# A change to a kernel

A Trainium2 kernel in raw Bass. Each change is traced through the code before it is run; then its result is given, and at the end why.

## The inputs

From the reference program:

~~~python
kernel_name = 'mk_conv_preact_d2_conv_nchw512_r4_0ec2b3'
~~~

The reference program's inputs, by name, type and shape:

~~~text
x: float32 [8, 128, 16, 16]
L0_conv_w_qkv: float32 [384, 128]
L0_conv_w_gate: float32 [4, 128]
L0_conv_b_gate: float32 [4]
L1_conv_W_qkv: float32 [128, 128]
L1_conv_b_qkv: float32 [128]
L1_conv_W_proj: float32 [128, 128]
L1_conv_b_proj: float32 [128]
~~~

## The kernel

This version passes the check below. Parts that the changes do not touch are left out, as marked.

~~~python
from contextlib import ExitStack
import concourse.bass as bass
from concourse import mybir
P = 128
B, H, W = 8, 16, 16
N = H * W
DIL = (1, 2, 4, 8)
ND = len(DIL)
CD = P // ND
HEADS = 2
HD = CD // HEADS
KK = 9
PHASES = 2
SLOTS = B // PHASES
QP = N // 4
QR = H // 4
# ... lines 17 to 19 left out
PAD = [d if d < 4 else 0 for d in DIL]
ROWS = [H + 2 * p for p in PAD]
# ... lines 22 to 25 left out
GB = 2
GROUPS = B // GB
NORM_ON_ACT = (4, 1, 3, 5, 7)
X_PIECES = ((0,), (2,), (4,), (6,), (1, 3), (5, 7))
NORMS_ON_DVE = ((2, 0), (3, 0), (3, 1))
NORMS_ON_ACT = ((0, 0), (0, 1), (1, 0), (1, 1), (2, 1))
PT_ON_DVE = ((2, 0), (2, 1))
PT_ON_ACT = ((0, 0), (0, 1), (1, 0), (1, 1), (3, 0), (3, 1))
# ... lines 34 to 39 stand in the diff
ACT = mybir.ActivationFunctionType
AX = mybir.AxisListType
W_QKV, W_GATE, W_1T, W_PT, W_B1, W_BP, W_BG, W_END = 0, 384, 388, 516, 644, 645, 646, 650
C_ID, C_GRP, C_RED, C_DIL, C_END = 0, 128, 256, 384, 388
def columns(d, ci):
    co = (ci - 1) * d
    return max(0, -co), min(W, W - co), co
def pieces(s):
    d = DIL[s]
    if PAD[s]:
        return [(3, 0, 1, 0, 0, 0, d, H)]
    return [(1, 1, 0, 0, 0, 0, 0, H), (2, 0, 2, d, -d, 0, d, H - d)]
# ... lines 52 to 58 left out
    after = [None, None, 0, 1, None, 3, 4, 6]
    return [(t, a, f) for (t, a), f in zip(pairs, after)]
ADDS = len(additions(0))
ADD_NEEDS = (1, 2, 2, 2, 3, 3, 3, 3)
# ... lines 63 to 67 left out
def view(t, offset, dims, p0=0, parts=P):
    step = t[:].ap[0][0]
    return bass.AP(t, p0 * step + offset, [[step, parts]] + [list(x) for x in dims if x[1] > 1])
def build(nc, x, wpack, consts, selc, out):
    with ExitStack() as ctx:
        def sb(name, shape, dtype=F32):
            return ctx.enter_context(nc.sbuf_tensor(name, shape, dtype))
        def sem(name):
            return ctx.enter_context(nc.semaphore(name))
        xt = sb("xt", [P, B, N])
# ... lines 78 to 84 stand in the diff
        qk = [sb(f"qk{s}", [P, KK, N]) for s in range(ND)]
        pv = [sb(f"pv{s}", [P, KK, N]) for s in range(ND)]
        acc = sb("acc", [P, PHASES, ND, N])
        shifted = sb("shifted", [P, KK, QP])
        prob = sb("prob", [P, PHASES, KK, QP])
        smax = sb("smax", [P, QP])
        ssum = sb("ssum", [P, QP])
# ... lines 92 to 110 left out
        signs = sb("signs", [P, 2])
        gtwo = sb("gtwo", [P, PHASES, ND // 2])
        gsum = sb("gsum", [P, PHASES])
        grec = sb("grec", [P, PHASES])
# ... lines 115 to 121 stand in the diff
        aex = sb("aex", [P, GROUPS, GB, HD1])
        asum = sb("asum", [P, GROUPS, GB])
# ... lines 124 to 139 stand in the diff
        red_loaded = sem("red_loaded")
        id_loaded = sem("id_loaded")
        grp_loaded = sem("grp_loaded")
        sel_zeroed = sem("sel_zeroed")
# ... lines 144 to 154 left out
        xn_ready = sem("xn_ready")
        xn_act_ready = sem("xn_act_ready")
        pexp_ready = sem("pexp_ready")
        glog_ready = sem("glog_ready")
        gate_ready = sem("gate_ready")
        gshift_ready = sem("gshift_ready")
        gexp_ready = sem("gexp_ready")
# ... lines 162 to 173 stand in the diff
        last_added = sem("last_added")
        restored = sem("restored")
        xn1_act_ready = sem("xn1_act_ready")
        xn1_ready = sem("xn1_ready")
# ... lines 178 to 192 left out
        ident = cs[:, C_ID:C_ID + P]
        def group(g):
            first = PHASES * GB * (g % 2) + g // 2
# ... lines 196 to 205 stand in the diff
        def piece_of(b):
            return [b in piece for piece in X_PIECES].index(True)
        LAST_UNIT = ND - 1
        def of_phase(ph):
            return slice(ph, B, PHASES)
        def operands(ph, s, n, target, slot):
            ci, ri = divmod(slot, 3)
            c0, c1, _ = columns(DIL[s], ci)
            r0, r1 = valid_rows(s, ri)
# ... lines 215 to 219 left out
        block = ctx.enter_context(nc.Block())
        @block.sync
        def _(sp):
            xv = x.rearrange("b c n -> c b n")
            for i in (0, 2):
                bs = x_slice(i)
                sp.dma_start(xt[:, bs, :], xv[:, bs, :]).then_inc(x_loaded[i], 16)
            sp.dma_start(cs[:, C_GRP:C_GRP + P], consts[:, C_GRP:C_GRP + P]).then_inc(grp_loaded, 16)
            sp.dma_start(wp[:, 0:W_1T], wpack[:, 0:W_1T]).then_inc(w_loaded, 16)
            for i in (4, 5):
                bs = x_slice(i)
                sp.dma_start(xt[:, bs, :], xv[:, bs, :]).then_inc(x_loaded[i], 16)
            sp.wait_ge(sum_ready, SLOTS + 2)
            sp.dma_start(cs[:, C_RED:C_END], consts[:, C_RED:C_END]).then_inc(red_loaded, 16)
            sp.dma_start(wp[:, W_1T:W_END], wpack[:, W_1T:W_END]).then_inc(rest_loaded, 16)
            sp.dma_start(cs[:, C_ID:C_ID + P], consts[:, C_ID:C_ID + P]).then_inc(id_loaded, 16)
# ... lines 236 to 241 stand in the diff
                sp.dma_start(out[b], x1[:, b, :]).then_inc(out_stored, 16)
            sp.wait_ge(out_stored, 16 * B)
        @block.gpsimd
        def _(pool):
            for cell, value in ((mhalf, -0.5), (minus, -1.0), (per_n, 1.0 / N)):
                nc.gpsimd.memset(cell[:], value).then_inc(cells_set, 1)
            nc.gpsimd.memset(sel[:], 0.0).then_inc(sel_zeroed, 1)
            for s in range(ND):
                if PAD[s]:
                    for t in (k[s], v[s]):
                        for r in (0, PAD[s] + H):
                            last = nc.gpsimd.memset(t[:, :, r:r + PAD[s], :], 0.0)
            last.then_inc(halo_zeroed, 1)
# ... lines 255 to 263 left out
            for ph in range(PHASES):
# ... lines 265 to 267 left out
                nc.gpsimd.tensor_tensor(nbias[:, bs], gst[:, bs, 0], rstd[:, bs], ALU.mult).then_inc(nbias_ready, 1)
            pool.wait_ge(nbias_ready, PHASES)
            link(nc.gpsimd.tensor_tensor(pooled[:], sums[:, :, 0], view(per_n, 0, [[0, B]]), ALU.mult))
            link(nc.gpsimd.tensor_tensor(pooled[:], pooled[:], rstd[:], ALU.mult))
            link(nc.gpsimd.tensor_tensor(pooled[:], pooled[:], nbias[:], ALU.add))
            for ph in range(PHASES):
# ... lines 274 to 279 stand in the diff
            link(nc.gpsimd.tensor_tensor(gtwo[:], gex[:, :, 0:2], gex[:, :, 2:4], ALU.add))
            link(nc.gpsimd.tensor_tensor(gsum[:], gtwo[:, :, 0], gtwo[:, :, 1], ALU.add))
            link(nc.gpsimd.tensor_tensor(grec[:], gsum[:], view(minus, 0, [[0, PHASES]]), ALU.pow))
# ... lines 283 to 288 stand in the diff
                    for n, (target, slot, after) in enumerate(additions(s)):
                        chunk = 12 * ph + 3 * s + ADD_NEEDS[n]
                        if n == 0 or ADD_NEEDS[n] > ADD_NEEDS[n - 1]:
                            pool.wait_ge(pv_ready, chunk)
                        if after is not None:
                            pool.wait_ge(added, base + after + 1)
                        o, a, b = operands(ph, s, n, target, slot)
# ... lines 296 to 303 left out
        def _(act):
# ... lines 305 to 310 left out
            def square_sum(n):
# ... lines 312 to 314 left out
                nc.scalar.activation(xn1[:, b // GB, b % GB, :], xt[:, b, :], ACT.Square,
                                     accum_out=sums[:, b, 1:2]).then_inc(square_ready, 1)
            def first_norm(b):
                act.wait_ge(nbias_ready, b % PHASES + 1)
                nc.scalar.activation(xn[:, b, :], xt[:, b, :], ACT.Identity, bias=nbias[:, b:b + 1],
                                     scale=rstd[:, b:b + 1]).then_inc(xn_act_ready, 1)
            def copy_tile(n):
# ... lines 322 to 329 stand in the diff
                    dst = (k, v)[kind - 1][s][:, ph, PAD[s]:PAD[s] + H, :]
                    nc.scalar.copy(dst, src.rearrange("p (r c) -> p r c", c=W)).then_inc(proj_copied, 1)
            def gate_exp():
                act.wait_ge(gshift_ready, 1)
                nc.scalar.activation(gex[:], gsh[:], ACT.Exp).then_inc(gexp_ready, 1)
# ... lines 335 to 338 left out
            def squares(g):
                for i in range(GB):
                    b = batch(g, i)
                    act.wait_ge(sum_ready, B + GB * g + i + 1)
# ... lines 343 to 349 left out
            def copy_projection(g, i):
                act.wait_ge(p1_ready, GB * g + i + 1)
                nc.scalar.activation(p1[:, g, i, :], ps[:, BANK[g] + i, 0:N], ACT.Identity,
                                     bias=wp[:, W_B1:W_B1 + 1]).then_inc(p1_copied, 1)
            def copy_pT(g, i):
                act.wait_ge(pT_ready, GB * g + i + 1)
                nc.scalar.copy(pT[:, g, 2 * i:2 * i + 2, :].rearrange("p a n -> p (a n)"),
                               ps[:, BANK[g] + i, 0:N]).then_inc(pT_copied, 1)
# ... lines 358 to 360 left out
            def copy_fused(g, i):
                act.wait_ge(mT_ready, GB * g + i + 1)
                nc.scalar.copy(mT[:, g, i, :], ps[:, BANK[g] + i, 0:P]).then_inc(mT_copied, 1)
            for n in range(5):
                square_sum(n)
            first_norm(4)
            for n in range(5, 7):
# ... lines 368 to 389 stand in the diff
            squares(1)
            for i in range(2):
                norm(0, i)
# ... lines 393 to 421 left out
        def _(dve):
# ... lines 423 to 440 left out
            def norm_bias(n, bs):
                dve.wait_ge(rstd_ready, n + 1)
                nc.vector.tensor_tensor(nbias[:, bs], gst[:, bs, 0], rstd[:, bs], ALU.mult).then_inc(nbias_ready, 1)
# ... lines 444 to 454 left out
            def first_norm(b):
                dve.wait_ge(rstd_ready, b % PHASES + 1)
                nc.vector.tensor_scalar(xn[:, b, :], xt[:, b, :], gst[:, b, 0:1], rstd[:, b:b + 1],
                                        ALU.add, ALU.mult).then_inc(xn_ready, 1)
            def gate_shift():
                dve.wait_ge(glog_ready, 1)
                dve.wait_ge(rest_loaded, 16)
                link(nc.vector.tensor_tensor(glog[:], ps[:, ST, 32:32 + PHASES * ND].rearrange("p (h s) -> p h s", s=ND),
                                             view(wp, W_BG, [[0, PHASES], [1, ND]]), ALU.add))
                link(nc.vector.tensor_reduce(gmax[:], glog[:], AX.X, ALU.max))
                nc.vector.tensor_tensor(gsh[:], glog[:], view(gmax, 0, [[1, PHASES], [0, ND]]),
# ... lines 466 to 483 stand in the diff
            def softmax_shift(ph):
                dve.wait_ge(scores_ready, ND * (ph + 1))
                link(nc.vector.tensor_reduce(smax[:], view(ps, 512 * SC[ph], [[1, QP], [256, 3], [QP, 3]]), AX.XY, ALU.max))
                if ph:
                    dve.wait_ge(exp_ready, ph)
                nc.vector.tensor_tensor(shifted[:].rearrange("p (c r) n -> p c r n", r=3),
                                        view(ps, 512 * SC[ph], [[256, 3], [QP, 3], [1, QP]]),
                                        view(smax, 0, [[0, 3], [0, 3], [1, QP]]), ALU.subtract).then_inc(shift_ready, 1)
            def softmax_divide(ph):
                dve.wait_ge(exp_ready, ph + 1)
                link(nc.vector.tensor_reduce(ssum[:], view(ps, 512 * SC[ph], [[1, QP], [QP, KK]]), AX.X, ALU.add))
                link(nc.vector.reciprocal(srec[:], ssum[:]))
                dve.wait_ge(gate_ready, 1)
                nc.vector.scalar_tensor_tensor(out=prob[:, ph, :, :], in0=view(ps, 512 * SC[ph], [[QP, KK], [1, QP]]),
                                               scalar=gate[:, ph:ph + 1], in1=view(srec, 0, [[0, KK], [1, QP]]),
# ... lines 499 to 508 stand in the diff
                nc_ = c1 - c0
                for n, ri, dri, r0, dr, a0, da, rows in pieces(s):
# ... lines 511 to 519 stand in the diff
                for n, (target, slot, after) in enumerate(additions(s)):
                    if n == 0 or ADD_NEEDS[n] > ADD_NEEDS[n - 1]:
                        dve.wait_ge(pv_ready, 12 * ph + 3 * s + ADD_NEEDS[n])
                    if after is not None:
                        dve.wait_ge(dve_added, done + after + 1)
                    o, a, b = operands(ph, s, n, target, slot)
                    nc.vector.tensor_tensor(o, a, b, ALU.add).then_inc(dve_added, 1)
            def add_last_column():
                s, middle = LAST_UNIT, 7
                dve.wait_ge(pv_ready, 12 * PHASES)
                for n, ri in enumerate((0, 2)):
                    r0, r1 = valid_rows(s, ri)
                    c0, c1, _ = columns(DIL[s], 2)
# ... lines 533 to 536 left out
            def first_residual(g):
                for i in range(GB):
                    dve.wait_ge(restored, GB * g + i + 1)
                    b = batch(g, i)
                    nc.vector.scalar_tensor_tensor(out=x1[:, b, :], in0=ps[:, BANK[g] + i, 0:N], scalar=1.0,
                                                   in1=xt[:, b, :], op0=ALU.mult, op1=ALU.add,
                                                   accum_out=sums1[:, b, 0:1]).then_inc(sum_ready, 1)
# ... lines 544 to 549 left out
            def attention_divide(g):
# ... lines 551 to 553 left out
                nc.vector.tensor_tensor(anorm[:, g], aex[:, g], view(arec, GB * g, [[1, GB], [0, HD1]]),
                                        ALU.mult).then_inc(anorm_ready, 1)
            def copy_pT(g, i):
                dve.wait_ge(pT_ready, GB * g + i + 1)
                nc.vector.tensor_copy(pT[:, g, 2 * i:2 * i + 2, :].rearrange("p a n -> p (a n)"),
                                      ps[:, BANK[g] + i, 0:N]).then_inc(pT_dve_copied, 1)
            def copy_fused(g, i):
                dve.wait_ge(mT_ready, GB * g + i + 1)
                nc.vector.tensor_copy(mT[:, g, i, :], ps[:, BANK[g] + i, 0:P]).then_inc(mT_dve_copied, 1)
            def second_residual(g, i):
                dve.wait_ge(fin_ready, GB * g + i + 1)
# ... lines 565 to 568 left out
            def norm(g, i):
                b = batch(g, i)
                dve.wait_ge(nbias_ready, PHASES + g + 1)
                nc.vector.tensor_scalar(xn1[:, g, i, :], x1[:, b, :], rstd[:, b:b + 1], nbias[:, b:b + 1],
                                        ALU.mult, ALU.add).then_inc(xn1_ready, 1)
# ... lines 574 to 581 left out
            multiply_qk(0, 0, 0)
            first_variance(1)
            for i in range(1, 3):
# ... lines 585 to 640 stand in the diff
            attention_divide(0)
            first_residual(2)
            first_residual(3)
# ... lines 644 to 668 left out
        def _(pe):
            def mm(o, w, m, start=True, stop=True):
                return nc.tensor.matmul(o, w, m, start=start, stop=stop)
            def keep_clock(n, bank=IDLE_BANK):
                for _ in range(n):
                    mm(ps[:, bank, 0:P], xt[:, 0, 0:P], xt[:, 0, 0:P])
            def first_stats(ph):
                if ph == 0:
                    pe.wait_ge(grp_loaded, 16)
                else:
                    pe.wait_ge(var_ready, ph)
                pe.wait_ge(sum_ready, SLOTS * (ph + 1))
# ... lines 681 to 709 stand in the diff
                for ph in range(PHASES):
                    last = mm(ps[:, ST, 32 + ND * ph:32 + ND * ph + ND], pexp[:, ph, :], wp[:, W_GATE:W_GATE + ND])
# ... lines 712 to 722 stand in the diff
                    for j in range(4):
                        i0, i1 = row_offsets(s, j)
                        def dims(offset, slot):
                            if s == 0:
                                return [[offset, n], [slot, 3], [1, QP]]
                            return [[slot, i1 - i0], [W, QR], [1, c1 - c0]]
                        o = view(ps, 512 * SC[ph] + 256 * ci + QP * i0 + c0, dims(256, QP), 32 * j, 32)
                        m = view(qk[s], (3 * ci + i0) * N + QP * j + c0, dims(3 * N, N))
                        last = mm(o, w, m, start=(s == 0), stop=(s == ND - 1 and ci > 0))
# ... lines 732 to 745 stand in the diff
                    dims = lambda slot, row: [[slot, i1 - i0], [row, QR], [1, c1 - c0]]
                    o = view(ps, 1024 * (c % 2) + 64 * QR * j + W * i0 + c0, dims(W, 64))
                    half = 64 * (j // 2)
                    m = view(prob, (ph * KK + 3 * ci + i0) * QP + c0, dims(QP, W), half, 64)
                    last = mm(o, sel[half:half + 64, j % 2, s, :], m)
                last.then_inc(spread_ready, 1)
# ... lines 752 to 760 stand in the diff
                                  ident[:, 32 * (GB * g + i):32 * (GB * g + i) + 32], acc[:, 0, s, :])
                    last.then_inc(restored, 1)
            def sum_second():
                def tile(s, t, first, r0=0, r1=H, c0=0, c1=W, start=False, stop=False):
                    dims = [[W, r1 - r0], [1, c1 - c0]]
                    at = r0 * W + c0
                    for j in range(SLOTS):
                        rows = slice(32 * j, 32 * j + 32)
                        last = mm(view(ps, 512 * (BANK[2] + j) + at, dims, 32 * s, 32), ident[rows, rows],
                                  view(t, first + at, dims, 32 * j, 32), start=start, stop=stop)
                        if stop and s == LAST_UNIT:
                            last.then_inc(restored, 1)
                pe.wait_ge(pv_ready, 12 * PHASES)
# ... lines 774 to 778 left out
                for slot in (3, 5, 1, 0, 2, 7):
                    ci, ri = divmod(slot, 3)
# ... lines 781 to 783 left out
            def group_stats(g):
                pe.wait_ge(sum_ready, B + GB * (g + 1))
                pe.wait_ge(square_ready, B + GB * (g + 1))
                mm(ps[:, BANK[g], 0:2 * GB].rearrange("p (i t) -> p i t", t=2), cs[:, C_GRP:C_GRP + P],
                   sums1[:, group(g), :]).then_inc(gstats_ready, 1)
            def project_second(g, i):
                if (g, i) in NORMS_ON_DVE:
                    pe.wait_ge(xn1_ready, NORMS_ON_DVE.index((g, i)) + 1)
                else:
                    pe.wait_ge(xn1_act_ready, NORMS_ON_ACT.index((g, i)) + 1)
                pe.wait_ge(rest_loaded, 16)
                mm(ps[:, BANK[g] + i, 0:N], wp[:, W_1T:W_1T + P], xn1[:, g, i, :]).then_inc(p1_ready, 1)
            def transpose(g, i):
                pe.wait_ge(p1_copied, GB * g + i + 1)
                for t in range(2):
                    last = nc.tensor.transpose(ps[:, BANK[g] + i, P * t:P * t + P],
                                               p1[:, g, i, P * t:P * t + P], ident)
                last.then_inc(pT_ready, 1)
            def attention(g):
                for i in range(GB):
                    if (g, i) in PT_ON_DVE:
                        pe.wait_ge(pT_dve_copied, PT_ON_DVE.index((g, i)) + 1)
                    else:
                        pe.wait_ge(pT_copied, PT_ON_ACT.index((g, i)) + 1)
                    for t in range(2):
                        for h in range(H1):
                            w = pT[:, g, 2 * i + t, HD1 * h:HD1 * h + HD1]
                            last = mm(ps[32 * h:32 * h + 32, BANK[g] + i, 0:HD1], w, w,
                                      start=(t == 0), stop=(t == 1))
                last.then_inc(att_ready, 1)
            def fuse(g, i):
                pe.wait_ge(anorm_ready, g + 1)
                for h in range(H1):
                    rows = slice(HD1 * h, HD1 * h + HD1)
                    last = mm(ps[rows, BANK[g] + i, 0:P], anorm[rows, g, i, :], wp[rows, W_PT:W_PT + P])
                last.then_inc(mT_ready, 1)
            def finish(g, i):
                if (g, i) in MT_ON_DVE:
                    pe.wait_ge(mT_dve_copied, MT_ON_DVE.index((g, i)) + 1)
                else:
                    pe.wait_ge(mT_copied, MT_ON_ACT.index((g, i)) + 1)
                mm(ps[:, BANK[g] + i, 0:N], mT[:, g, i, :], p1[:, g, i, :]).then_inc(fin_ready, 1)
            pe.wait_ge(x_loaded[0], 16)
# ... lines 827 to 895 stand in the diff
            attention(1)
            sum_second()
            for i in range(2):
                fuse(0, i)
            pe.wait_ge(ashift_ready, 2)
            keep_clock(2, BANK[1] + 1)
# ... lines 902 to 929 left out
def kernel(**inputs):
# ... lines 931 to 939 left out
    p = np.arange(P)
    score = np.arange(32)
    head_of = 2 * (p // CD) + p % CD // HD
    reduce_ = np.zeros((P, ND, 32), np.float32)
    for s in range(ND):
        reduce_[p, s, 8 * s + head_of] = 1
# ... lines 946 to 953 stand in the diff
              "selc_dram": selc}
    nc = bacc.Bacc("TRN2", target_bir_lowering=False, num_devices=1)
    args = [nc.dram_tensor(n, a.shape, mybir.dt.from_np(a.dtype), kind="ExternalInput").ap() for n, a in arrays.items()]
    out = nc.dram_tensor("out_dram", (B, P, N), F32, kind="ExternalOutput").ap()
# ... lines 958 to 960 left out
~~~

## The check

Each version is built for the chip and then run in the instruction-level simulator with its race detector on. The run must end, and the outputs must be finite and agree with the reference within bounds. A version can fail by a data race, a semaphore race, a deadlock, NaN or inf, wrong values, a read of memory that it has not written, or a refusal by the build. The simulator fills memory that was never written with NaN and refuses most reads of bytes that still belong to an earlier tile.

## Change 1, to the kernel above

~~~diff
--- before.py
+++ after.py
@@ -34,6 +34,7 @@
 MT_ON_DVE = ((0, 0), (3, 1))
 MT_ON_ACT = ((0, 1), (1, 0), (1, 1), (2, 0), (2, 1), (3, 0))
 POOL_SUMS = (ND, 2)
+PE_UNITS = 2
 RSQRT_AFTER = ((1, 0, 4), (1, 1, 0))
 F32 = mybir.dt.float32
 ALU = mybir.AluOpType
@@ -78,7 +79,7 @@
         xn = sb("xn", [P, B, N])
         wp = sb("wp", [P, W_END])
         cs = sb("cs", [P, C_END])
-        sel = sb("sel", [P, 2, ND, P])
+        sel = sb("sel", [P, 2, PE_UNITS, P])
         q = sb("q", [P, ND, PHASES, N])
         k = [sb(f"k{s}", [P, PHASES, ROWS[s], W]) for s in range(ND)]
         v = [sb(f"v{s}", [P, PHASES, ROWS[s], W]) for s in range(ND)]
@@ -115,7 +116,8 @@
         gsel = sb("gsel", [P, PHASES])
         gate = sb("gate", [P, PHASES])
         x1 = sb("x1", [P, B, N])
-        xn1 = sb("xn1", [P, GROUPS, GB, N])
+        late = sb("late", [P, ND - PE_UNITS, KK * N])
+        xn1 = late[:, 0, 0:B * N].rearrange("p (g i n) -> p g i n", g=GROUPS, i=GB)
         pT = sb("pT", [P, GROUPS, GB * 2, P])
         amax = sb("amax", [P, GROUPS, GB])
         ash = sb("ash", [P, GROUPS, GB, HD1])
@@ -124,16 +126,21 @@
         arec = sb("arec", [P, GROUPS, GB])
         anorm = sb("anorm", [P, GROUPS, GB, HD1])
         mT = sb("mT", [P, GROUPS, GB, P])
-        p1 = sb("p1", [P, GROUPS, GB, N])
+        p1 = late[:, 1, 0:B * N].rearrange("p (g i n) -> p g i n", g=GROUPS, i=GB)
         ps = ctx.enter_context(nc.psum_tensor("ps", [P, 8, 512], F32))
         SC = (4, 6)
         ST = 7
-        PROJ_BANKS = (0, 1, 2, 3, 6)
+        PROJ_BANKS = (0, 1, 6)
         IDLE_BANK = 5
-        BANK = (4, 6, 0, 2)
-        Q_IN_PSUM = [(0, 0, 0)] + [(0, s, PHASES - 1) for s in range(2, ND)]
-        def q_columns(s):
-            return 512 * SC[0] + N * (s % 2) if s else 512 * IDLE_BANK
+        BANK = (0, 2, 4, 6)
+        HALF = 512 // 2
+        Q_AT = {(0, 0): 512 * 5, (0, 1): 512 * 2, (0, 2): 512 * 3, (1, 0): 512 * 2, (1, 1): 512 * 3}
+        V_AT = {2: 512 * 5 + HALF, 3: 512 * 7 + HALF}
+        VALUE_BANK = 4
+        DVE_PRODUCTS = list(Q_AT)
+        POOL_PRODUCTS = [(0, 3), (1, 2), (1, 3)]
+        SUM_ORDER = [(0, s) for s in range(ND)] + [(1, 0), (1, 2), (1, 1), (1, 3)]
+        DMA_SPREADS = [(ph, s) for ph in range(PHASES) for s in range(PE_UNITS, ND)]
         x_loaded = [sem(f"x_loaded{i}") for i in range(len(X_PIECES))]
         w_loaded = sem("w_loaded")
         rest_loaded = sem("rest_loaded")
@@ -162,12 +169,15 @@
         proj_ready = sem("proj_ready")
         proj_copied = sem("proj_copied")
         q_ready = sem("q_ready")
+        v_ready = sem("v_ready")
         qk_ready = sem("qk_ready")
+        pool_qk_ready = sem("pool_qk_ready")
         scores_ready = sem("scores_ready")
         shift_ready = sem("shift_ready")
         exp_ready = sem("exp_ready")
         prob_ready = sem("prob_ready")
         spread_ready = sem("spread_ready")
+        spread_loaded = {unit: sem(f"spread_loaded{unit[0]}{unit[1]}") for unit in DMA_SPREADS}
         pv_ready = sem("pv_ready")
         added = sem("added")
         dve_added = sem("dve_added")
@@ -196,10 +206,28 @@
             return slice(first, first + PHASES * (GB - 1) + 1, PHASES)
         def batch(g, i):
             return group(g).start + PHASES * i
-        tiles = []
-        for ph in range(PHASES):
-            tiles += [(kind, s, ph) for s in range(ND) for kind in (0, 1) if (kind, s, ph) not in Q_IN_PSUM]
-            tiles += [(2, s, ph) for s in range(ND)]
+        tiles = [(1, s, 0) for s in range(ND)] + [(0, 3, 0), (1, 0, 1), (1, 2, 1), (0, 2, 1), (1, 3, 1), (0, 3, 1), (1, 1, 1)]
+        tiles += [(2, s, ph) for ph in range(PHASES) for s in range(PE_UNITS)]
+        def copied_by(kind, s, ph):
+            return tiles.index((kind, s, ph)) + 1
+        def copy_source(n):
+            kind, s, ph = tiles[n]
+            if kind == 2 and ph:
+                return 512 * VALUE_BANK + HALF * s
+            return 512 * PROJ_BANKS[n % len(PROJ_BANKS)]
+        def summed(ph, s):
+            return SUM_ORDER.index((ph, s)) + 1
+        def spread_buffer(ph, s):
+            return (qk[s], 0) if ph else (late, (s - PE_UNITS) * KK * N)
+        def query_operands(ph, s, ci):
+            c0, c1, co = columns(DIL[s], ci)
+            in_psum = (ph, s) in Q_AT
+            first = Q_AT[ph, s] if in_psum else (s * PHASES + ph) * N
+            for n, ri, dri, r0, dr, a0, da, rows in pieces(s):
+                o = view(qk[s], (3 * ci + ri) * N + r0 * W + c0, [[dri * N + dr * W, n], [W, rows], [1, c1 - c0]])
+                a = view(ps if in_psum else q, first + r0 * W + c0, [[dr * W, n], [W, rows], [1, c1 - c0]])
+                b = view(k[s], (ph * ROWS[s] + a0) * W + c0 + co, [[da * W, n], [W, rows], [1, c1 - c0]])
+                yield o, a, b
         def x_slice(i):
             piece = X_PIECES[i]
             return slice(piece[0], piece[-1] + 1, PHASES)
@@ -236,6 +264,19 @@
             sp.wait_ge(sel_zeroed, 1)
             for j in range(4):
                 sp.dma_start(sel[32 * j:32 * j + 32, j % 2, :, :], selc).then_inc(sel_loaded, 16)
+            def spread_by_dma(ph, s):
+                t, first = spread_buffer(ph, s)
+                step = t[:].ap[0][0]
+                row = prob[:].ap[0][0]
+                for j in range(4):
+                    u = 32 * j + 2 * SLOTS * s
+                    src = bass.AP(prob, u * row + ph * KK * QP, [[row, P // HD], [0, HD], [1, KK * QP]])
+                    dst = bass.AP(t, first + KK * QP * j, [[step, P], [1, KK * QP]])
+                    sp.dma_start(dst, src).then_inc(spread_loaded[ph, s], 16)
+            for ph in range(PHASES):
+                sp.wait_ge(prob_ready, ph + 1)
+                for s in range(PE_UNITS, ND):
+                    spread_by_dma(ph, s)
             for n in range(B):
                 b = batch(n // GB, n % GB)
                 sp.wait_ge(out_ready, n + 1)
@@ -274,6 +315,15 @@
                 dst = pexp[:, ph, :].rearrange("p (i j h) -> p i j h", j=SLOTS, h=HEADS)
                 nc.gpsimd.tensor_copy(dst, view(pooled, ph, [[0, P // (SLOTS * HEADS)], [PHASES, SLOTS], [0, HEADS]])
                                       ).then_inc(pexp_ready, 1)
+            def multiply_qk(ph, s):
+                pool.wait_ge(proj_copied, max(copied_by(0, s, ph), copied_by(1, s, ph)))
+                if ph:
+                    pool.wait_ge(scores_ready, summed(0, s))
+                for ci in range(3):
+                    for o, a, b in query_operands(ph, s, ci):
+                        last = nc.gpsimd.tensor_tensor(o, a, b, ALU.mult)
+                last.then_inc(pool_qk_ready, 1)
+            multiply_qk(0, 3)
             pool.wait_ge(gexp_ready, 1)
             pool.wait_ge(red_loaded, 16)
             nc.gpsimd.tensor_tensor(gpick[:], gex[:], view(cs, C_DIL, [[0, PHASES], [1, ND]]), ALU.mult)
@@ -283,6 +333,8 @@
             link(nc.gpsimd.tensor_tensor(gpick[:, :, 0:2], gpick[:, :, 0:2], gpick[:, :, 2:4], ALU.add))
             link(nc.gpsimd.tensor_tensor(gsel[:], gpick[:, :, 0], gpick[:, :, 1], ALU.add))
             nc.gpsimd.tensor_tensor(gate[:], gsel[:], grec[:], ALU.mult).then_inc(gate_ready, 1)
+            multiply_qk(1, 2)
+            multiply_qk(1, 3)
             base = 0
             for ph in range(PHASES):
                 for s in range(POOL_SUMS[ph]):
@@ -322,8 +374,8 @@
                 kind, s, ph = tiles[n]
                 if n == 0:
                     act.wait_ge(halo_zeroed, 1)
-                act.wait_ge(proj_ready, n + 1)
-                src = ps[:, PROJ_BANKS[n % len(PROJ_BANKS)], 0:N]
+                act.wait_ge(proj_ready, max(n + 1, len(tiles) if (kind, ph) == (2, 1) else 0))
+                src = view(ps, copy_source(n), [[1, N]])
                 if kind == 0:
                     nc.scalar.copy(q[:, s, ph, :], src).then_inc(proj_copied, 1)
                 else:
@@ -368,22 +420,20 @@
                 square_sum(n)
             copy_tile(0)
             square_sum(7)
-            for n in range(1, 3):
+            for n in range(1, 4):
                 copy_tile(n)
             first_norm(1)
             first_norm(3)
-            copy_tile(3)
             copy_tile(4)
-            copy_tile(5)
             first_norm(5)
             first_norm(7)
-            for n in range(6, 10):
+            gate_exp()
+            for n in range(5, 8):
                 copy_tile(n)
-            gate_exp()
-            for n in range(10, 17):
+            for n in range(8, 11):
                 copy_tile(n)
             softmax_exp(0)
-            for n in range(17, len(tiles)):
+            for n in range(11, len(tiles)):
                 copy_tile(n)
             softmax_exp(1)
             squares(0)
@@ -466,18 +516,11 @@
                                         ALU.subtract).then_inc(gshift_ready, 1)
             def multiply_qk(ph, s, ci):
                 if ci == 0:
-                    dve.wait_ge(proj_copied, tiles.index((1, s, ph)) + 1)
+                    dve.wait_ge(proj_copied, copied_by(1, s, ph))
+                    dve.wait_ge(q_ready, DVE_PRODUCTS.index((ph, s)) + 1)
                 if ph and ci == 0:
-                    dve.wait_ge(scores_ready, s + 1)
-                in_psum = (0, s, ph) in Q_IN_PSUM
-                if in_psum and ci == 0:
-                    dve.wait_ge(q_ready, len(Q_IN_PSUM) if ph else 1)
-                c0, c1, co = columns(DIL[s], ci)
-                for n, ri, dri, r0, dr, a0, da, rows in pieces(s):
-                    o = view(qk[s], (3 * ci + ri) * N + r0 * W + c0, [[dri * N + dr * W, n], [W, rows], [1, c1 - c0]])
-                    a = view(ps if in_psum else q, (q_columns(s) if in_psum else (s * PHASES + ph) * N) + r0 * W + c0,
-                             [[dr * W, n], [W, rows], [1, c1 - c0]])
-                    b = view(k[s], (ph * ROWS[s] + a0) * W + c0 + co, [[da * W, n], [W, rows], [1, c1 - c0]])
+                    dve.wait_ge(scores_ready, summed(0, s))
+                for o, a, b in query_operands(ph, s, ci):
                     last = nc.vector.tensor_tensor(o, a, b, ALU.mult)
                 if ci == 2:
                     last.then_inc(qk_ready, 1)
@@ -499,10 +542,14 @@
                                                op0=ALU.mult, op1=ALU.mult).then_inc(prob_ready, 1)
             def multiply_pv(ph, s, chunk):
                 ci = CENTRE_FIRST[chunk]
-                c = 12 * ph + 3 * s + chunk
-                if chunk == 0:
-                    dve.wait_ge(proj_copied, tiles.index((2, s, ph)) + 1)
-                dve.wait_ge(spread_ready, c + 1)
+                if s < PE_UNITS:
+                    c = 3 * (PE_UNITS * ph + s) + chunk
+                    if chunk == 0:
+                        dve.wait_ge(proj_copied, copied_by(2, s, ph))
+                    dve.wait_ge(spread_ready, c + 1)
+                elif chunk == 0:
+                    dve.wait_ge(v_ready, DMA_SPREADS.index((ph, s)) + 1)
+                    dve.wait_ge(spread_loaded[ph, s], 16 * 4)
                 if ph and chunk == 0:
                     dve.wait_ge(added, ADDS * (s + 1))
                 c0, c1, co = columns(DIL[s], ci)
@@ -511,9 +558,23 @@
                     o = view(pv[s], (3 * ci + ri) * N + r0 * W + c0, [[dri * N + dr * W, n], [W, rows], [1, nc_]])
                     if ci == 1 and n == 1:
                         o = view(acc, (ph * ND + s) * N, [[W, rows], [1, nc_]])
-                    a = view(ps, 1024 * (c % 2) + 64 * r0 + W * ri + c0, [[W * dri + 64 * dr, n], [64, rows], [1, nc_]])
-                    b = view(v[s], (ph * ROWS[s] + a0) * W + c0 + co, [[da * W, n], [W, rows], [1, nc_]])
-                    last = nc.vector.tensor_tensor(o, a, b, ALU.mult)
+                    if s < PE_UNITS:
+                        a = view(ps, 1024 * (c % 2) + 64 * r0 + W * ri + c0, [[W * dri + 64 * dr, n], [64, rows], [1, nc_]])
+                        b = view(v[s], (ph * ROWS[s] + a0) * W + c0 + co, [[da * W, n], [W, rows], [1, nc_]])
+                        last = nc.vector.tensor_tensor(o, a, b, ALU.mult)
+                        continue
+                    t, first = spread_buffer(ph, s)
+                    quarter = KK * QP
+                    for i in range(1 if nc_ == W else n):
+                        m = n if nc_ == W else 1
+                        row, slot, at = r0 + dr * i, 3 * ci + ri + dri * i, a0 + da * i
+                        block = [[QR * W, rows // QR], [W, QR], [1, nc_]] if nc_ < W else [[1, rows * W]]
+                        o = view(acc if ci == 1 and n == 1 else pv[s], (ph * ND + s) * N if ci == 1 and n == 1 else
+                                 slot * N + row * W + c0, [[dri * N + dr * W, m]] + block)
+                        a = view(t, first + quarter * (row // QR) + slot * QP + c0, [[dri * QP + quarter * dr // QR, m]] +
+                                 ([[quarter, rows // QR], [W, QR], [1, nc_]] if nc_ < W else [[quarter, rows // QR], [1, QP]]))
+                        b = view(ps, V_AT[s] + at * W + c0 + co, [[da * W, m]] + block)
+                        last = nc.vector.tensor_tensor(o, a, b, ALU.mult)
                 last.then_inc(pv_ready, 1)
             def add_neighbours(ph, s):
                 done = ADDS * (s - POOL_SUMS[ph])
@@ -585,56 +646,43 @@
                 multiply_qk(0, 0, i)
             for i in range(3):
                 multiply_qk(0, 1, i)
-            for i in range(2):
+            multiply_qk(0, 2, 0)
+            gate_shift()
+            for i in range(1, 3):
                 multiply_qk(0, 2, i)
-            gate_shift()
-            multiply_qk(0, 2, 2)
-            for i in range(3):
-                multiply_qk(0, 3, i)
             for i in range(2):
                 multiply_qk(1, 0, i)
             softmax_shift(0)
             multiply_qk(1, 0, 2)
-            multiply_qk(1, 1, 0)
             softmax_divide(0)
-            for i in range(1, 3):
+            for i in range(3):
                 multiply_qk(1, 1, i)
-            for i in range(2):
+            for i in range(3):
                 multiply_pv(0, 0, i)
-            multiply_qk(1, 2, 0)
-            multiply_pv(0, 0, 2)
-            for i in range(1, 3):
-                multiply_qk(1, 2, i)
+            softmax_shift(1)
             for i in range(2):
                 multiply_pv(0, 1, i)
-            for i in range(3):
-                multiply_qk(1, 3, i)
+            softmax_divide(1)
             multiply_pv(0, 1, 2)
-            for i in range(3):
-                multiply_pv(0, 2, i)
-            softmax_shift(1)
-            for i in range(2):
-                multiply_pv(0, 3, i)
-            softmax_divide(1)
-            multiply_pv(0, 3, 2)
-            for i in range(3):
-                multiply_pv(1, 0, i)
-            multiply_pv(1, 1, 0)
+            for s in range(PE_UNITS, ND):
+                for i in range(3):
+                    multiply_pv(0, s, i)
+            for s in range(PE_UNITS):
+                for i in range(3):
+                    multiply_pv(1, s, i)
+            for i in range(2):
+                multiply_pv(1, 2, i)
             first_residual(0)
-            multiply_pv(1, 1, 1)
+            multiply_pv(1, 2, 2)
+            first_residual(1)
+            multiply_pv(1, 3, 0)
             second_variance(0)
-            first_residual(1)
-            multiply_pv(1, 1, 2)
+            multiply_pv(1, 3, 1)
             second_variance(1)
-            for i in range(2):
-                multiply_pv(1, 2, i)
+            multiply_pv(1, 3, 2)
+            add_neighbours(1, 2)
             second_norm_bias(0)
             second_norm_bias(1)
-            multiply_pv(1, 2, 2)
-            multiply_pv(1, 3, 0)
-            add_neighbours(1, 2)
-            for i in range(1, 3):
-                multiply_pv(1, 3, i)
             add_last_column()
             attention_shift(0)
             attention_shift(1)
@@ -681,29 +729,37 @@
                 pe.wait_ge(square_ready, SLOTS * (ph + 1))
                 mm(ps[:, ST, 0:2 * SLOTS].rearrange("p (j t) -> p j t", t=2), cs[:, C_GRP:C_GRP + P],
                    sums[:, of_phase(ph), :]).then_inc(gstats_ready, 1)
+            def project_to(at, kind, s, ph):
+                w0 = W_QKV + P * kind + CD * s
+                for j in range(SLOTS):
+                    last = mm(view(ps, at, [[1, N]], 32 * j, 32), wp[:, w0:w0 + CD], xn[:, PHASES * j + ph, :])
+                return last
+            def wait_norms(ph):
+                for j in range(SLOTS):
+                    b = PHASES * j + ph
+                    every = [PHASES * i + h for h in range(PHASES) for i in range(SLOTS)]
+                    same = [x for x in every if (x in NORM_ON_ACT) == (b in NORM_ON_ACT)]
+                    pe.wait_ge(xn_act_ready if b in NORM_ON_ACT else xn_ready, same.index(b) + 1)
             def project(n):
                 kind, s, ph = tiles[n]
-                if n == 0:
-                    pe.wait_ge(w_loaded, 16)
-                bank = PROJ_BANKS[n % len(PROJ_BANKS)]
-                if n >= len(PROJ_BANKS):
+                if kind == 2 and ph:
+                    pe.wait_ge(prob_ready, 1)
+                elif n >= len(PROJ_BANKS):
                     pe.wait_ge(proj_copied, n - len(PROJ_BANKS) + 1)
-                w0 = W_QKV + P * kind + CD * s
-                for j in range(SLOTS):
-                    b = PHASES * j + ph
-                    if n == 0 or tiles[n - 1][2] != ph:
-                        every = [PHASES * i + h for h in range(PHASES) for i in range(SLOTS)]
-                        same = [x for x in every if (x in NORM_ON_ACT) == (b in NORM_ON_ACT)]
-                        pe.wait_ge(xn_act_ready if b in NORM_ON_ACT else xn_ready, same.index(b) + 1)
-                    last = mm(ps[32 * j:32 * j + 32, bank, 0:N], wp[:, w0:w0 + CD], xn[:, b, :])
-                last.then_inc(proj_ready, 1)
+                project_to(copy_source(n), kind, s, ph).then_inc(proj_ready, 1)
             def project_query(ph, s):
                 if ph:
-                    pe.wait_ge(prob_ready, 1)
-                for j in range(SLOTS):
-                    last = mm(view(ps, q_columns(s), [[1, N]], 32 * j, 32), wp[:, W_QKV + CD * s:W_QKV + CD * s + CD],
-                              xn[:, PHASES * j + ph, :])
-                last.then_inc(q_ready, 1)
+                    pe.wait_ge(qk_ready, DVE_PRODUCTS.index((0, s + 1)) + 1)
+                project_to(Q_AT[ph, s], 0, s, ph).then_inc(q_ready, 1)
+            def project_value(ph, s):
+                if ph:
+                    pe.wait_ge(prob_ready, PHASES)
+                    pe.wait_ge(pv_ready, 3 * s + 3)
+                elif s == 2:
+                    pe.wait_ge(qk_ready, 1)
+                else:
+                    pe.wait_ge(gshift_ready, 1)
+                project_to(V_AT[s], 2, s, ph).then_inc(v_ready, 1)
             def gate_logits():
                 pe.wait_ge(pexp_ready, PHASES)
                 pe.wait_ge(var_ready, PHASES)
@@ -712,11 +768,13 @@
                 last.then_inc(glog_ready, 1)
             def sum_scores(ph, s):
                 if s == 0 and ph:
-                    pe.wait_ge(proj_copied, len(tiles))
-                    pe.wait_ge(gshift_ready, 1)
+                    pe.wait_ge(proj_copied, copied_by(2, 1, 0))
                 if s == 0 and ph == 0:
                     pe.wait_ge(red_loaded, 16)
-                pe.wait_ge(qk_ready, ND * ph + s + 1)
+                if (ph, s) in DVE_PRODUCTS:
+                    pe.wait_ge(qk_ready, DVE_PRODUCTS.index((ph, s)) + 1)
+                else:
+                    pe.wait_ge(pool_qk_ready, POOL_PRODUCTS.index((ph, s)) + 1)
                 w = cs[:, C_RED + 32 * s:C_RED + 32 * s + 32]
                 for ci, n in ((0, 2), (2, 1)) if s == 0 else ((0, 1), (1, 1), (2, 1)):
                     c0, c1, _ = columns(DIL[s], ci) if s else (0, W, 0)
@@ -732,14 +790,17 @@
                 last.then_inc(scores_ready, 1)
             def spread(ph, s, chunk):
                 ci = CENTRE_FIRST[chunk]
-                c = 12 * ph + 3 * s + chunk
-                if c % 12 == 0:
+                c = 3 * (PE_UNITS * ph + s) + chunk
+                if s == 0 and chunk == 0:
                     pe.wait_ge(prob_ready, ph + 1)
                 if c == 0:
                     pe.wait_ge(sel_loaded, 64)
-                    pe.wait_ge(proj_copied, len(tiles))
+                    pe.wait_ge(proj_copied, copied_by(2, 1, 0))
+                if c == 1:
+                    pe.wait_ge(qk_ready, len(DVE_PRODUCTS))
                 if c >= 2:
-                    pe.wait_ge(pv_ready, c - 1)
+                    before = c - 2
+                    pe.wait_ge(pv_ready, 12 * (before // (3 * PE_UNITS)) + before % (3 * PE_UNITS) + 1)
                 c0, c1, _ = columns(DIL[s], ci)
                 for j in (0, 2, 1, 3):
                     i0, i1 = row_offsets(s, j)
@@ -752,9 +813,8 @@
             def restore(g):
                 if g == 0:
                     pe.wait_ge(added, ADDS * POOL_SUMS[0])
-                pe.wait_ge(prob_ready, g + 1)
-                pe.wait_ge(qk_ready, ND * PHASES)
-                pe.wait_ge(id_loaded, 16)
+                    pe.wait_ge(pv_ready, 12 + 3 * PE_UNITS)
+                    pe.wait_ge(id_loaded, 16)
                 for i in range(GB):
                     for s in range(ND):
                         last = mm(ps[32 * s:32 * s + 32, BANK[g] + i, 0:N],
@@ -827,69 +887,67 @@
             keep_clock(4)
             first_stats(0)
             keep_clock(5)
+            pe.wait_ge(w_loaded, 16)
+            wait_norms(0)
             project(0)
             project_query(0, 0)
             project(1)
+            project_query(0, 1)
             first_stats(1)
-            for n in range(2, 10):
+            project(2)
+            project_query(0, 2)
+            for n in range(3, 5):
                 project(n)
+            project_value(0, 2)
+            sum_scores(0, 0)
             gate_logits()
-            sum_scores(0, 0)
-            project(10)
-            project(11)
+            wait_norms(1)
+            for n in range(5, 8):
+                project(n)
             sum_scores(0, 1)
-            project(12)
-            project(13)
+            project_query(1, 0)
             for i in range(2, 4):
                 sum_scores(0, i)
-            for n in range(14, len(tiles)):
+            for n in range(8, 11):
                 project(n)
+            project_query(1, 1)
+            for n in range(11, 13):
+                project(n)
+            project_value(0, 3)
+            spread(0, 0, 0)
             sum_scores(1, 0)
-            spread(0, 0, 0)
-            for i in range(2, ND):
-                project_query(1, i)
             spread(0, 0, 1)
-            keep_clock(3)
+            sum_scores(1, 2)
             spread(0, 0, 2)
+            sum_scores(1, 1)
+            sum_scores(1, 3)
             for i in range(2):
                 spread(0, 1, i)
-            sum_scores(1, 1)
-            keep_clock(1)
+            keep_clock(2, VALUE_BANK)
+            for n in range(13, 15):
+                project(n)
             spread(0, 1, 2)
-            spread(0, 2, 0)
-            sum_scores(1, 2)
-            keep_clock(1)
-            for i in range(1, 3):
-                spread(0, 2, i)
-            sum_scores(1, 3)
-            for i in range(2):
-                spread(0, 3, i)
-            keep_clock(2)
-            spread(0, 3, 2)
-            keep_clock(6)
+            spread(1, 0, 0)
+            spread(1, 0, 1)
+            project_value(1, 2)
+            keep_clock(2, SC[1])
+            project_value(1, 3)
+            keep_clock(2, SC[1])
+            spread(1, 0, 2)
             for i in range(3):
-                spread(1, 0, i)
-            spread(1, 1, 0)
-            restore(0)
-            spread(1, 1, 1)
-            group_stats(0)
-            restore(1)
-            spread(1, 1, 2)
-            group_stats(1)
-            for i in range(2):
-                spread(1, 2, i)
-            keep_clock(2, BANK[1] + 1)
-            spread(1, 2, 2)
-            keep_clock(1, BANK[1] + 1)
-            spread(1, 3, 0)
+                spread(1, 1, i)
+            keep_clock(2, SC[1])
+            for g in range(2):
+                restore(g)
+            for g in range(2):
+                group_stats(g)
+            keep_clock(4, SC[1])
             for i in range(2):
                 project_second(0, i)
             for i in range(2):
                 project_second(1, i)
             for i in range(2):
                 transpose(0, i)
-            for i in range(1, 3):
-                spread(1, 3, i)
             transpose(1, 0)
             attention(0)
             transpose(1, 1)
@@ -946,8 +1004,8 @@
     consts = np.concatenate([
         np.eye(P, dtype=np.float32), (p[:, None] // GC == p // GC).astype(np.float32) / (GC * N), reduce_.reshape(P, -1),
         (p[:, None] % 32 // 8 == np.arange(ND)).astype(np.float32)], axis=1)
-    selc = np.zeros((32, ND, P), np.float32)
-    for s in range(ND):
+    selc = np.zeros((32, PE_UNITS, P), np.float32)
+    for s in range(PE_UNITS):
         selc[:, s, :] = score[:, None] == 8 * s + head_of
     arrays = {"x_dram": np.ascontiguousarray(get("x").reshape(B, P, N)),
               "wpack_dram": np.ascontiguousarray(wpack), "consts_dram": np.ascontiguousarray(consts),
~~~

### Trace

1. Hunks in order.
- Constants: `PE_UNITS = 2`. `sel` shrinks. `late` [P, 2, 2304] is added; `xn1` and `p1` become views of its halves.
- PSUM map: `PROJ_BANKS=(0,1,6)`, `BANK=(0,2,4,6)`, `Q_AT` banks 5, 2, 3, `V_AT` upper halves of 5 and 7, `VALUE_BANK` 4.
- Semaphores: `v_ready`, `pool_qk_ready`, four `spread_loaded`.
- Helpers: a `tiles` list of 15, `copied_by`, `summed`, `spread_buffer`, `query_operands`.
- SP: `spread_by_dma`. Pool: `multiply_qk` for (0,3), (1,2), (1,3).
- ACT: new copy order and source. DVE: `multiply_pv` gains a DMA path; schedule redone.
- PE: `project_to`, `project_value`, new waits, schedule redone. Host: smaller `selc`.

2. Space. `late` adds 2·2304·4 = 18432 B per partition. The old `xn1` and `p1` gave 8192 B each, and `sel` drops from 4096 to 2048 B. The net change is 0 B.

3. Aliasing of `late`. Early `square_sum` dumps into `xn1`, which is half 0. Do these meet the phase 0 DMA? SP waits `prob_ready`, which descends from scores, projections, and `first_stats` waiting on `square_ready`, so the dumps are over. Later users of both halves follow `sum_ready` from `first_residual`, which DVE issues after `multiply_pv(0, 3)` has consumed `late`. Phase 1 spreads go to `qk[2]` and `qk[3]`; `prob_ready` 2 implies all eight `scores_ready`, so PE has finished reading them.

4. Tile indices: copied counts are k(0,s) 1 to 4, q(0,3) 5, k(1,0) 6, k(1,2) 7, q(1,2) 8, k(1,3) 9, q(1,3) 10, k(1,1) 11, v(0,0) 12, v(0,1) 13, v(1,0) 14, v(1,1) 15. Tile 3 reuses bank 0 with `proj_copied` 1. Tile 8 reuses bank 6 with count 6, which is tile 5. Tile 12 waits 10. All match the rotation by three. Tiles 13 and 14 share bank 4; ACT waits for `len(tiles)`, so no copy reads that bank while PE writes its other half.

5. Queries. PE issues (0,0), (0,1), (0,2), (1,0), (1,1), the order of `DVE_PRODUCTS`. (1,0) rewrites bank 2 after `qk_ready` 2, product (0,1). (1,1) rewrites bank 3 after `qk_ready` 3. Spread c=1 takes banks 2 and 3 after `qk_ready` 5. Every DVE reader is finished before the overwrite.

6. Bank 5 under accumulation: could `project_value(0, 2)` with start clear partial scores? The Trainium skill's PSUM page says a first matmul clears the written bits of its whole bank on the quadrants it writes. PE issues it before `sum_scores(0, 0)`, after `qk_ready` 1 for Q(0,0), so scores accumulate undisturbed. In bank 7, V(0,3) follows `gshift_ready` (logits read) and precedes `sum_scores(1, 0)`. Clearing bits leaves V's data alone.

7. V reuse. V(1,2) waits `prob_ready` 2 and `pv_ready` 9; DVE order makes the ninth increment pv(0,2) chunk 2. V(1,3) waits 12. DVE waits `v_ready` 3 and 4, in PE order. Exp of phase 1 touches bank 7, but DVE reads V(0,3) only after `softmax_divide(1)`. That separates ACT from DVE there.

8. Spread ring, c = 0..11. c=0 waits 13 copies, freeing banks 0 and 1. c=2 waits `pv_ready` 1. c=7 has before=5 and waits 6. c=8 has before=6 and waits 13, the first chunk of phase 1. c=11 waits 16. `restore(0)` waits 12+6=18, the last DVE read of banks 0 to 3. The removed `prob_ready` and `qk_ready` waits of `restore` are implied by that count.

9. Liveness. ACT reaches copies 13 and 14 before `softmax_exp(1)`. PE projects them after spread c=4, needing `pv_ready` 3; DVE supplies that before `softmax_shift(1)`. That shift needs `scores_ready` 8, and PE issues `sum_scores(1, 3)` before those projections, needing Pool's third product. Pool needs copies 8 and 10, made before exp(0). Then exp(1), divide(1) and pv(0,1,2) follow. Earlier, `gate_exp` needs `gate_shift`, needing logits after `qk_ready` 1 and `pexp_ready`, which Pool raises before `multiply_qk(0, 3)`. No cycle appears.

10. Pool products write `qk[2]` and `qk[3]` in phase 1 after `scores_ready` 3 and 4, `summed(0, s)`. Their q and k are SBUF copies, so GpSimd touches no PSUM. Counts 1, 2, 3 follow `POOL_PRODUCTS`.

11. DMA spread. Source rows are u = 32j+8s to u+7, each repeated 16 times; the destination has 128 partitions. Head of p is 2·(p//32)+(p%32)//16 = p//16, so row 8s+p//16 of quarter j reaches p. Only dim 0 steps partitions on both sides. Lists are [8,16,576] against [128,576]: equal counts of 73728, different ranks. No printed line shows a rank check. Four DMAs add 64, and DVE waits 64, the full count.

12. DVE addressing for s=2: the paired piece has row 4, slot 0, then row 0, slot 2. The source step is 2·64+576·(−4)//4 = −448; direct offsets are 576 and 128, also −448. For s=3, 128−1152 = −1024, from 1152 to 128. Narrow columns run row piece by row piece with m=1. At full width the output list is [2,192] and the buffer's [2,3,64]: same element order, different rank. Whether the builder insists on equal shapes is not visible, and the Trainium skill does not say. One input is SBUF and one PSUM, within the limit of one PSUM input.

13. Second half. `sum_second` writes banks 4 to 7, consistent with `BANK[2]=4`, `BANK[3]=6`, after `pv_ready` 24. Printed `keep_clock` calls at bank 6 follow `prob_ready` 2. Lines 902 to 929 are left out; a default bank 5 there cannot be judged.

14. Weighing. No race, cycle or wrong index was found. The riskiest access is the DMA-fed product reading `late` and V in PSUM; `spread_loaded` 64 and `v_ready` close it. The residual doubt is a build refusal over unequal ranks. The forecast is a pass.

Verdict before the run: it passes the check (chance of passing: 72 in 100).

### Result

The version passed the check. It also gave the right result on a Trainium2 chip.

## Why change 1 passed

A near version failed with a data race:

~~~text
PsumBankConflict: PSUM bank conflict (core 0): PE WRITE(ps) and the earlier Activation READ(ps) both use PSUM bank 4, partitions 0-31, and nothing orders them: the earlier instruction is Activation instruction #33 and engine PE is only synchronized with Activation instructions through #31.
Prior Instruction I-341 : ACT TensorCopy wait:S[proj_ready]>=15 out=[dt.float32@v1_set+352:[[640, 128], [1, 256]]] in=[dt.float32@ps_set+2304:[[4096, 128], [1, 256]]]  update:S[proj_copied]++1
[cut]
~~~

From that version to this one:

~~~diff
--- before.py
+++ after.py
@@ -924,8 +924,8 @@
             for i in range(2):
                 spread(0, 1, i)
+            keep_clock(2, VALUE_BANK)
             for n in range(13, 15):
                 project(n)
             spread(0, 1, 2)
-            keep_clock(2, VALUE_BANK)
             spread(1, 0, 0)
             spread(1, 0, 1)
~~~

The tightest place is PSUM bank 4. `project(13)` and `project(14)` put V(1,0) and V(1,1) there (`VALUE_BANK = 4`), and ACT copies both out after `proj_ready` 15. `keep_clock(2, VALUE_BANK)` writes bank 4 as well. In this version it runs before the projections. By then `spread(0, 0, 0)` has made PE wait `prob_ready` 1, which follows ACT's exp and DVE's divide on that bank, so nothing still reads it.

The near version ran it after `project(14)` and `spread(0, 1, 2)`. That spread waits only `pv_ready` 4, which says nothing of these copies. The message fits: I-341 waits `S[proj_ready]>=15` and reads `ps_set+2304`, that is 512·4+256, into `v1_set+352`: tile 14. PE was synchronized with ACT only through #31, and this read is #33.

The next printed PE write to bank 4 in the new order is `sum_second`, after `pv_ready` 24. DVE raises that after `multiply_pv(1, 1, 0)` has waited `proj_copied` 15.

The deciding rule is in the message and the Trainium skill's PSUM page: two engines must not touch one bank and quadrant unordered, even at disjoint columns.

The trace in hindsight. Step 4 came nearest to the deciding place: ACT waits for `len(tiles)`, so neither copy of bank 4 overlaps the second projection. But no step asks about `keep_clock(2, VALUE_BANK)`, another PE writer of bank 4; step 13 treats only the calls at bank 6 and the left-out lines. So the closing claim that no race was found skipped the access that the near version gets wrong. Steps 7 and 8 hold on recount (9 and 12; 6, 13, 16 and 18). The pass settles the doubt of steps 11 and 12: the build accepts the unequal ranks. Step 13 left a default bank 5 in left-out lines unjudged; the run reported no conflict there.

To carry over. When dummy matmuls that keep the clock up are aimed at a PSUM bank that also carries live tiles, check their place in PE order: after the last reader that PE has waited for and before the matmuls whose results another engine will read.
